# A change to a kernel

A Trainium2 kernel in raw Bass. Each change is traced through the code before it is run; then its result is given, and at the end why.

## The inputs

From the reference program:

~~~python
kernel_name = 'mk_prb_d1_jaxref_r8_b42707'
_drawn_inputs = setup_inputs
def setup_inputs(seed: int=0):
    np.random.seed(seed)
    _w = jnp.asarray
    def _L0_attn_setup():
        import jax, jax.numpy as jnp
        import numpy as np
        B, T, D, R = (4, 256, 128, 32)
        key = jax.random.key(seed)
        kx, ku = jax.random.split(key)
        x = jax.random.normal(kx, (B, T, D), dtype=jnp.float32)
        U = jax.random.normal(ku, (D, R), dtype=jnp.float32) * 0.05
        return {'x': x, 'U': U}
    _L0_attn_in = _L0_attn_setup()
    def _L0_ffn_setup():
        import jax, jax.numpy as jnp
        import numpy as np
        B, S, H = (4, 256, 128)
        E, K = (8, 2)
        I_R, I_S = (4 * H, 8 * H)
        CAP_FACTOR = 1.25
        SCALE = 1.0
        key = jax.random.key(seed)
        ks = jax.random.split(key, 9)
        std = 0.02
        return {'x': jax.random.normal(ks[0], (B, S, H), jnp.float32), 'router_w': std * jax.random.normal(ks[1], (E, H), jnp.float32), 'rg': std * jax.random.normal(ks[2], (E, H, I_R), jnp.float32), 'ru': std * jax.random.normal(ks[3], (E, H, I_R), jnp.float32), 'rd': std * jax.random.normal(ks[4], (E, I_R, H), jnp.float32), 'sg': std * jax.random.normal(ks[5], (H, I_S), jnp.float32), 'su': std * jax.random.normal(ks[6], (H, I_S), jnp.float32), 'sd': std * jax.random.normal(ks[7], (I_S, H), jnp.float32)}
    _L0_ffn_in = _L0_ffn_setup()
    _d = {'L0_attn_x': _L0_attn_in['x'], 'L0_attn_U': _L0_attn_in['U'], 'L0_ffn_router_w': _L0_ffn_in['router_w'], 'L0_ffn_rg': _L0_ffn_in['rg'], 'L0_ffn_ru': _L0_ffn_in['ru'], 'L0_ffn_rd': _L0_ffn_in['rd'], 'L0_ffn_sg': _L0_ffn_in['sg'], 'L0_ffn_su': _L0_ffn_in['su'], 'L0_ffn_sd': _L0_ffn_in['sd']}
    _x0 = _d['L0_attn_x']
    _d['L0_attn_x'] = jax.random.normal(jax.random.fold_in(jax.random.key(seed), 1), (4, 512, 128), dtype=_x0.dtype)
    del _x0
    return _d
def setup_inputs(seed=0):
    import zlib
    import numpy as np
    out = dict(_drawn_inputs(seed))
    spreads = {}
    factors = {'L0_attn_U': 8.0,
     'L0_ffn_router_w': 8.0,
     'L0_ffn_rg': 8.0,
     'L0_ffn_ru': 8.0,
     'L0_ffn_rd': 8.0,
     'L0_ffn_sg': 6.802,
     'L0_ffn_su': 6.762,
     'L0_ffn_sd': 6.765}
    for name, (base, spread) in spreads.items():
        noise = np.random.default_rng([zlib.crc32(name.encode()), seed]).standard_normal(out[name].shape)
        drawn = base * np.exp(spread * noise) if base else spread * noise
        out[name] = jnp.asarray(drawn.astype(out[name].dtype))
    for name, factor in factors.items():
        out[name] = (out[name] * factor).astype(out[name].dtype)
    return out
~~~

## The kernel

This version passes the check below. Parts that the changes do not touch are left out, as marked.

~~~python
from contextlib import ExitStack
import concourse.bass as bass
from concourse import mybir
ALU = mybir.AluOpType
ACT = mybir.ActivationFunctionType
AX_X = mybir.AxisListType.X
F32 = mybir.dt.float32
F32R = mybir.dt.float32r
BF16 = mybir.dt.bfloat16
I32 = mybir.dt.int32
P = 128
LN_EPS = 1e-5
# ... lines 13 to 15 left out
def moe_attention_kernel(nc, x_in, U_in, rw_in, rg_in, ru_in, rd_in, sg_in, su_in, sd_in, out):
    B, S, D = x_in.shape
    R = U_in.shape[1]
    E, _, IR = rg_in.shape
    IS = sg_in.shape[1]
    assert D == P and S == 512 and R == 32 and TOP_K == 2
# ... lines 22 to 26 left out
    CS = IS // P
# ... lines 28 to 35 left out
    RW = D + 2
# ... lines 37 to 40 left out
    NR = slice(3 * R, 3 * R + 4 * B)
    SPREAD = ()
    ORDER = [("block", b, c) for b in range(EARLY) for c in range(CS)]
# ... lines 44 to 47 left out
    ORDER += [("block", B - 1, c) for c in range(len(SPREAD), CS)]
# ... lines 49 to 61 left out
    def closing_chunk(job):
        kind, i = job
        return at[kind, i, (CS if kind == "block" else CR) - 1]
# ... lines 65 to 76 left out
    routed_dram = nc.dram_tensor("routed_dram", (2 * T, D), F32).ap()
# ... lines 78 to 80 left out
    with ExitStack() as ctx:
        def sb(name, shape, dt=F32):
            return ctx.enter_context(nc.sbuf_tensor(name, shape, dt))
        def sem(name):
            return ctx.enter_context(nc.semaphore(name))
        acc = sb("acc", [P, NT, D])
# ... lines 87 to 111 left out
        assert CAP % (2 * R) == 0 and (E - 1) * CAP < 256 * 2 * R
        slot0 = sb("slot0", [P, E, NT], BF16)
        half = sb("half", [P, 4 * B])
        rw_raw = sb("rw_raw", [E, D])
        U_raw = sb("U_raw", [P, R])
        UW_hi = sb("UW_hi", [P, 3 * R + E], F32R)
        UW_lo = sb("UW_lo", [P, 3 * R + E], F32R)
        U_hi, U_lo = [t[:, 0:3 * R].rearrange("p (j r) -> p j r", j=3) for t in (UW_hi, UW_lo)]
        rw_hi, rw_lo = [t[:, 3 * R:3 * R + E] for t in (UW_hi, UW_lo)]
# ... lines 121 to 155 left out
        sd = sb("sd", [P, CS, D])
# ... lines 157 to 165 left out
        rd_raw = sb("rd_raw", [P, 2, CR, D])
        def down_weights_of(e):
            s = e % RD
            if s < 2:
                return rd_hi[:, s, :, :], rd_lo[:, s, :, :]
            return rd_more[:, s - 2, 0, :, :], rd_more[:, s - 2, 1, :, :]
        xg = sb("xg", [P, XB, 3, RW])
        xgT_hi = sb("xgT_hi", [P, 2, CAP], F32R)
        xgT_lo = sb("xgT_lo", [P, 2, CAP], F32R)
        silu = sb("silu", [P, 2, S])
        hid_s = sb("hid_s", [P, CS, S])
        hid_hi = sb("hid_hi", [P, PARTS, S], F32R)
        hid_lo = sb("hid_lo", [P, PARTS, S], F32R)
        assert CS == 2 * TG and B % 2 == 0
        assert CS * D + 2 * CR * D <= T
        sd_hi, sd_lo = [t[:, 0:CS * D].rearrange("p (c d) -> p c d", c=CS) for t in (yL, yR)]
        rd_hi, rd_lo = [t[:, CS * D:CS * D + 2 * CR * D].rearrange("p (s c d) -> p s c d", s=2, c=CR)
                        for t in (yL, yR)]
        turned_out = sb("turned_out", [P, S])
        eo = sb("eo", [P, 2, 3, D])
        with ExitStack() as room:
            probs = room.enter_context(nc.sbuf_tensor("probs", [P, 2, TG, S], F32))
            ysq = room.enter_context(nc.sbuf_tensor("ysq", [P, S], F32))
            norm_parts = room.enter_context(nc.sbuf_tensor("norm_parts", [P, S], F32R))
            lgT = room.enter_context(nc.sbuf_tensor("lgT", [P, S], F32))
        with ExitStack() as room:
            ew_more = room.enter_context(nc.sbuf_tensor("ew_more", [P, 2, 2, 2, IR], F32R))
            rd_more = room.enter_context(nc.sbuf_tensor("rd_more", [P, 2, 2, CR, D], F32R))
        with ExitStack() as room:
            routed = room.enter_context(nc.sbuf_tensor("routed", [P, 2, NT, D], F32))
        bank = [ctx.enter_context(nc.psum_tensor(f"bank{i}", [P, 512], F32)) for i in range(8)]
        gate_b = [bank[0], bank[2]]
        up_ring = [bank[1], bank[3], bank[4]]
        down_b = [bank[4], bank[5]]
        sums_b = bank[5]
        turn_b = [bank[6], bank[7]]
        y_b = [bank[4], bank[6], bank[5], bank[7]]
        assert B * R == P
        norm_b = bank[6]
        first_down_b = down_b[1]
        LR = slice(3 * R, 3 * R + E)
# ... lines 207 to 212 stand in the diff
            return bank[FIRST_BANKS[q][0]] if q < FIRST else gate_b[(q - FIRST) % 2]
        def up_bank(q):
            return bank[FIRST_BANKS[q][1]] if q < FIRST else up_ring[(q - FIRST) % 3]
        rw_ps = turn_b[1][:, 2 * P:2 * P + E]
        assert 4 * E == P // B
        lg_ps = bank[0][:, :].rearrange("p (j g i) -> p j g i", j=TG, g=B)[:, :, :, 0:E]
        rank_cols = slice(NT * 2 * E, NT * 3 * E)
        rank_ps = bank[0][:, rank_cols].rearrange("p (e t) -> p e t", e=E)
        tot_ps = bank[0][:, NT * 3 * E:NT * 4 * E]
        x_in_s = [sem(f"x_loaded{g}") for g in range(B)]
        x_second_half = sem("x_second_half")
        rw_loaded, U_loaded = sem("rw_loaded"), sem("U_loaded")
        sw_loaded = [sem(f"sw_loaded{h}") for h in range(3)]
        sd_loaded = sem("sd_loaded")
        ew_loaded = [sem(f"ew_loaded{i}") for i in range(2)]
        rd_loaded = [sem(f"rd_loaded{i}") for i in range(2)]
        xg_loaded = [sem(f"xg_loaded{i}") for i in range(XB)]
        xg_padded = sem("xg_padded")
        slots_emptied = sem("slots_emptied")
        scattered = sem("scattered")
        eo_written = [sem(f"eo_written{i}") for i in range(2)]
        routed_loaded = [[sem(f"routed_loaded{k}{g}") for g in range(B)] for k in range(2)]
        row2_copied = sem("row2_copied")
        routed_zeroed = sem("routed_zeroed")
        out_written = sem("out_written")
        pool_step = sem("pool_step")
        ids_set, ident_set, consts = sem("ids_set"), sem("ident_set"), sem("consts")
        fill_set, fill_zeroed = sem("fill_set"), sem("fill_zeroed")
        ones_set, slot0_set = sem("ones_set"), sem("slot0_set")
        dve_step = sem("dve_step")
        ve_ready = sem("ve_ready")
        root_ready = sem("root_ready")
        rstd_ready, nmr_ready = sem("rstd_ready"), sem("nmr_ready")
        xn_ready = sem("xn_ready")
        xn_ready_act, xn_ready_pool = sem("xn_ready_act"), sem("xn_ready_pool")
        lgT_zeroed = sem("lgT_zeroed")
# ... lines 249 to 255 stand in the diff
        ysq_ready, n_done, nhi_ready = sem("ysq_ready"), sem("n_done"), sem("nhi_ready")
        norm_split, yL_ready = sem("norm_split"), sem("yL_ready")
        y_lo_s, first_yR = sem("y_lo_s"), sem("first_yR")
        e2_asked, e2_ready = sem("e2_asked"), sem("e2_ready")
        sel_ready, rank_done = sem("sel_ready"), sem("rank_done")
        pos_ready = sem("pos_ready")
        slots_ready = sem("slots_ready")
        score_done, prob_ready = sem("score_done"), sem("prob_ready")
        att_done, att_added = sem("att_done"), sem("att_added")
        sw_hi_s, sw_ready, sw_ready_dve = sem("sw_hi_s"), sem("sw_ready"), sem("sw_ready_dve")
        ew_hi_s, ew_split_dve, ew_split_pool = sem("ew_hi_s"), sem("ew_split_dve"), sem("ew_split_pool")
        rd_hi_s, rd_split_dve, rd_split_pool = sem("rd_hi_s"), sem("rd_split_dve"), sem("rd_split_pool")
        xg_turned, xg_hi_s, xg_ready = sem("xg_turned"), sem("xg_hi_s"), sem("xg_ready")
        gate_done, chunk_done = sem("gate_done"), sem("chunk_done")
        silu_ready, hid_ready = sem("silu_ready"), sem("hid_ready")
        first_down, end_down, turned = sem("first_down"), sem("end_down"), sem("turned")
        sd_hi_s, sd_split = sem("sd_hi_s"), sem("sd_split")
        hid_hi_s, hid_split, parts_used = sem("hid_hi_s"), sem("hid_split"), sem("parts_used")
        out_copied = sem("out_copied")
        block_added, eo_ready = sem("block_added"), sem("eo_ready")
        summed = sem("summed")
        def wait_expert_weights(engine, e):
            if e < DVE_WEIGHTS:
                engine.wait_ge(ew_split_dve, 2 * (e + 1))
            else:
                engine.wait_ge(ew_split_pool, e - DVE_WEIGHTS + 1)
        def wait_expert_down_weights(engine, e):
            if e < DVE_DOWN_WEIGHTS:
                engine.wait_ge(rd_split_dve, e + 1)
            else:
                engine.wait_ge(rd_split_pool, e - DVE_DOWN_WEIGHTS + 1)
        block = ctx.enter_context(nc.Block())
        @block.sync
        def _(sp):
            def load_expert_weights(e, s):
                sp.dma_start(ew_raw[:, s, 0, :], rg_in[e]).then_inc(ew_loaded[s], 16)
                sp.dma_start(ew_raw[:, s, 1, :], ru_in[e]).then_inc(ew_loaded[s], 16)
            def load_down(e, s):
# ... lines 294 to 322 left out
            sp.dma_start(sd[:, :, :], sd_in.rearrange("(c p) d -> p c d", p=P)).then_inc(sd_loaded, 16)
# ... lines 324 to 326 left out
            sp.wait_ge(sw_ready, CS // 2 - 1)
# ... lines 328 to 331 left out
            sp.dma_start(routed_dram.rearrange("(p a) d -> p a d", p=P),
                         fill[:, 2:RW].rearrange("p (o d) -> p o d", o=1).to_broadcast([P, 2 * T // P, D])
# ... lines 334 to 380 left out
        def _(pool):
# ... lines 382 to 413 left out
            G.memset(lgT[:, :], 0.0).then_inc(lgT_zeroed, 1)
# ... lines 415 to 479 left out
        def _(act):
# ... lines 481 to 494 left out
            def y_hi(g):
                cols = slice(S * g, S * g + S)
                C.copy(yL[0:3 * R, cols], y_source(g)[0:3 * R, :])
                C.copy(yR[0:3 * R, cols], y_source(g)[0:3 * R, :]).then_inc(y_hi_s, 1)
            def keep_y():
                act.wait_ge(y_done, 3)
                C.copy(y_kept[0:3 * R, :], y_b[2][0:3 * R, :]).then_inc(y_kept_s, 1)
            def square_y(g):
                own, copy = slice(R * g, R * g + R), slice(R * min(g, 2), R * min(g, 2) + R)
                if g == 2:
                    act.wait_ge(y_kept_s, 1)
                else:
                    act.wait_ge(y_done, g + 1)
                C.activation(ysq[own, :], y_source(g)[copy, :], ACT.Square).then_inc(ysq_ready, 1)
            def copy_logits(g):
                act.wait_ge(y_done, g + 1)
                C.copy(lgT[R * g:R * g + E, :], y_b[g][LR, :]).then_inc(lgT_copied, 1)
# ... lines 512 to 529 left out
            def silu_chunk(q):
                act.wait_ge(gate_done, q + 1)
                if q >= 2:
                    act.wait_ge(hid_ready, q - 1)
                n = width(q)
                C.activation(silu[:, q % 2, 0:n], gate_bank(q)[:, 0:n], ACT.Silu).then_inc(silu_ready, 1)
            def split_hi(q):
                w, n = nth_split[q], width(q)
                act.wait_ge(hid_ready, q + 1)
# ... lines 539 to 552 left out
                        act.wait_ge(att_done, 2 * B)
                C.copy(weights_of(e)[0][:, w, :], ew_raw[:, e % 2, w, :]).then_inc(ew_hi_s, 1)
            def round_down_weights(e):
                act.wait_ge(rd_loaded[e % 2], 16 * (e // 2 + 1))
                if e >= RD:
                    act.wait_ge(parts_used, nth_split[at["expert", e - RD, CR - 1]] + 1)
                elif e >= 2:
                    act.wait_ge(y_ready, B - 1)
                    act.wait_ge(lg_done, 1)
                C.copy(down_weights_of(e)[0], rd_raw[:, e % 2, :, :]).then_inc(rd_hi_s, 1)
            def slots_hi(e):
                act.wait_ge(xg_turned, e + 1)
                if e >= 2:
                    act.wait_ge(chunk_done, at["expert", e - 2, CR - 1] + 1)
                C.copy(xgT_hi[:, e % 2, :], turn_b[0][:, 0:CAP]).then_inc(xg_hi_s, 1)
            def round_shared(i):
                cols = slice(2 * P * i, 2 * P * (i + 1))
                act.wait_ge(sw_loaded[min(i, 2)], 32)
                C.copy(sw_hi[:, :, cols], sw_raw[:, :, cols]).then_inc(sw_hi_s, 1)
            root_of(PASSES[0])
            normalize(0)
            round_shared(0)
            turned_hi(0)
            round_shared(1)
            act.wait_ge(U_loaded, 16)
            for j in range(3):
                last = C.copy(U_hi[:, j, :], U_raw[:, :])
            last.then_inc(U_hi_s, 1)
            act.wait_ge(rw_turned, 1)
            C.copy(rw_hi, rw_ps).then_inc(rw_hi_s, 1)
            root_of(PASSES[1])
            silu_chunk(0)
            round_shared(2)
            normalize(1)
            silu_chunk(1)
            normalize(2)
            turned_hi(1)
            normalize(3)
            silu_chunk(2)
# ... lines 592 to 602 stand in the diff
            silu_chunk(5)
            square_y(2)
            square_y(3)
            y_hi(0)
            silu_chunk(6)
            silu_chunk(7)
            act.wait_ge(e2_asked, 1)
            C.activation(e2[:, :], m2[:, :], ACT.Exp)
            C.activation(th[:, :], m2[:, :], ACT.Tanh, scale=0.5).then_inc(e2_ready, 1)
            n_hi()
            y_hi(1)
            y_hi(2)
            n_left(0)
            first_n_right()
            exps(0, range(TG - 1))
            n_left(1)
            exps(0, [TG - 1])
            y_hi(3)
            exps(1)
            n_left(2)
            n_left(3)
            exps(2)
            round_weights(0, 0)
            round_weights(0, 1)
            act.wait_ge(sd_loaded, 16)
            exps(3)
            C.copy(sd_hi, sd[:, :, :]).then_inc(sd_hi_s, 1)
            for q in range(FIRST, len(ORDER)):
                kind, i, c = ORDER[q]
                if job_after(q) is not None:
                    copy_out(job_after(q))
                silu_chunk(q)
                if q == CLOSE:
                    copy_out(len(JOBS) - 1)
                if q - 1 in nth_split:
                    split_hi(q - 1)
                if kind == "block" and i == WIDE[0]:
                    if c == 0:
                        round_down_weights(0)
# ... lines 642 to 666 left out
        def _(dve):
# ... lines 668 to 680 left out
            for g in range(B):
                V.memset(half[R * g:R * g + R, 4 * g:4 * g + 4], -0.5)
                if g > 0:
                    V.memset(half[R * g:R * g + R, 0:4 * g], 0.0)
                if g < B - 1:
                    V.memset(half[R * g:R * g + R, 4 * g + 4:4 * B], 0.0)
# ... lines 687 to 731 left out
            def route_logits():
                dve.wait_ge(lg_done, 1)
# ... lines 734 to 745 left out
                then(V.tensor_tensor(key[:, :, :], z2[:, :, :], ids, ALU.add))
                then(V.tensor_reduce(i1, key[:, :, :], AX_X, ALU.min))
                mark(V.tensor_tensor(chosen[:, 0, :, :], ids, per_token(i1), ALU.is_equal))
            def route_next():
                settle()
                then(V.scalar_tensor_tensor(out=z2[:, :, :], in0=chosen[:, 0, :, :], scalar=-1000.0, in1=z[:, :, :],
                                            op0=ALU.mult, op1=ALU.add))
                V.tensor_reduce(m2[:, :], z2[:, :, :], AX_X, ALU.max).then_inc(e2_asked, 1)
                dve.wait_ge(e2_asked, 1)
                mark(V.tensor_tensor(key[:, :, :], z2[:, :, :], per_token(m2[:, :]), ALU.is_lt))
            def route_second():
                settle()
                then(V.scalar_tensor_tensor(out=z2[:, :, :], in0=key[:, :, :], scalar=float(E), in1=ids,
                                            op0=ALU.mult, op1=ALU.add))
                V.tensor_reduce(i2, z2[:, :, :], AX_X, ALU.min).then_inc(second_ready, 1)
            def route_chosen():
                dve.wait_ge(second_ready, 1)
                V.tensor_tensor(later[:, :], i1, i2, ALU.is_gt).then_inc(later_ready, 1)
                then(V.tensor_tensor(chosen[:, 1, :, :], ids, per_token(i2), ALU.is_equal))
                V.tensor_tensor(sel[:, :, :], chosen[:, 0, :, :], chosen[:, 1, :, :], ALU.add
                                ).then_inc(sel_ready, 1)
            def route_slots():
                flat = lambda a: a.rearrange("p e t -> p (e t)")
                dve.wait_ge(rank_done, 1)
                then(V.tensor_tensor_scan(flat(incl[:, :, :]), seg[:, :], tot_ps, 0.0, ALU.mult, ALU.add))
                V.tensor_tensor(pos[:, :, :], incl[:, :, :], rank_ps, ALU.add).then_inc(pos_ready, 1)
                dve.wait_ge(pos_ready, 1)
                every = pos[:, :, :].rearrange("p e t -> p t e").rearrange("p (o t) e -> p o t e", o=1)
                then(V.tensor_tensor(pick[:, :, :, :], chosen[:, :, :, :], every.to_broadcast([P, 2, NT, E]), ALU.mult))
                then(V.tensor_reduce(slot_f[:, :, :], pick[:, :, :, :], AX_X, ALU.add))
                dve.wait_ge(ends_ready, 1)
                then(V.tensor_tensor(over[:, :, :], slot_f[:, :, :], ends[:, :, :], ALU.is_ge))
                V.scalar_tensor_tensor(out=slot_i[:, :, :], in0=over[:, :, :], scalar=float(NO_SLOT),
                                       in1=slot_f[:, :, :], op0=ALU.mult, op1=ALU.max).then_inc(slots_ready, 1)
            def y_lo(g):
                cols = slice(S * g, S * g + S)
                ps = y_source(g)
                dve.wait_ge(y_hi_s, g + 1)
                V.tensor_tensor(yR[R:2 * R, cols], ps[R:2 * R, :], yL[R:2 * R, cols].bitcast(F32),
# ... lines 785 to 794 stand in the diff
                                       scalar=minus_lo[NR, 0:1], in1=norm_b[NR, :],
                                       op0=ALU.mult, op1=ALU.add).then_inc(norm_split, 1)
            def n_right(g):
                dve.wait_ge(norm_split, 1)
                V.tensor_scalar(yR[NR, S * g:S * g + S], norm_parts[NR, :].bitcast(F32),
                                first_two[g][NR, :], last_two[g][NR, :], ALU.mult, ALU.add
                                ).then_inc(y_ready, 1)
            def add_attention(b, h):
                dve.wait_ge(att_done, 2 * b + h + 1)
                o = down_b[h][:, 0:2 * (D + 1)].rearrange("p (r c) -> p r c", r=2)
                t = TG * b + 2 * h
                then(V.reciprocal(rden[:, t:t + 2], o[:, :, D]))
                for r in range(2):
                    last = V.scalar_tensor_tensor(out=acc[:, t + r, :], in0=o[:, r, 0:D],
                                                  scalar=rden[:, t + r:t + r + 1], in1=acc[:, t + r, :],
                                                  op0=ALU.mult, op1=ALU.add)
                last.then_inc(att_added, 1)
            def mult_chunk(q):
                kind, i, c = ORDER[q]
                n, up = width(q), up_bank(q)
                dve.wait_ge(silu_ready, q + 1)
                dve.wait_ge(chunk_done, q + 1)
                hid = up[:, 0:n] if q in nth_split else hid_s[:, c, :]
                V.tensor_tensor(hid, up[:, 0:n], silu[:, q % 2, 0:n], ALU.mult).then_inc(hid_ready, 1)
            def split_lo(q):
                w, n = nth_split[q], width(q)
                dve.wait_ge(hid_hi_s, w + 1)
                V.tensor_tensor(hid_lo[:, w % PARTS, 0:n], up_bank(q)[:, 0:n],
                                hid_hi[:, w % PARTS, 0:n].bitcast(F32), ALU.subtract).then_inc(hid_split, 1)
            def split_weights(e, w):
                dve.wait_ge(ew_hi_s, 2 * e + w + 1)
                hi, lo = weights_of(e)
                V.tensor_tensor(lo[:, w, :], ew_raw[:, e % 2, w, :], hi[:, w, :].bitcast(F32), ALU.subtract
                                ).then_inc(ew_split_dve, 1)
            def split_down_weights(e):
                dve.wait_ge(rd_hi_s, e + 1)
                hi, lo = down_weights_of(e)
                V.tensor_tensor(lo, rd_raw[:, e % 2, :, :], hi.bitcast(F32), ALU.subtract).then_inc(rd_split_dve, 1)
            def slots_lo(e):
# ... lines 834 to 836 left out
            def block_sum(b):
                if b == 0:
                    dve.wait_ge(first_down, 1)
                    source = first_down_b
# ... lines 841 to 846 left out
            def expert_out(e):
                dve.wait_ge(turned, JOBS.index(("expert", e)) + 1)
                if e >= 2:
                    dve.wait_ge(eo_written[e % 2], 48 * (e // 2))
                V.tensor_tensor(eo[:, e % 2, :, :], turn_b[1][:, 0:3 * D].rearrange("p (r d) -> p r d", r=3),
                                xg[:, e % XB, :, 0:1].to_broadcast([P, 3, D]), ALU.mult).then_inc(eo_ready, 1)
            def end_block_sum(h):
                dve.wait_ge(end_down, h + 1)
                t = TG * (B - 1) + 2 * h
                a = acc[:, t:t + 2, :].rearrange("p t d -> p (t d)")
                V.tensor_tensor(a, (turn_b[0], sums_b)[h][:, 0:2 * D], a, ALU.add).then_inc(block_added, 1)
            def add_routed(k, g):
                if g < B - 1:
                    dve.wait_ge(block_added, g + 1)
                dve.wait_ge(routed_loaded[k][g], 16)
                ts = slice(TG * g, TG * g + TG)
                V.tensor_tensor(acc[:, ts, :], routed[:, k, ts, :], acc[:, ts, :], ALU.add).then_inc(summed, 1)
            stats_of(0)
            variances_of(PASSES[0])
            rstd_of(PASSES[0])
            normalize(0)
            stats_of(1)
            stats_of(2)
            stats_of(3)
            turned_lo(0)
            variances_of(PASSES[1])
            rstd_of(PASSES[1])
            normalize(1)
            dve.wait_ge(rw_hi_s, 1)
            V.tensor_tensor(rw_lo, rw_ps, rw_hi.bitcast(F32), ALU.subtract).then_inc(rw_ready, 1)
            mult_chunk(0)
            third = slice(4 * P, 6 * P)
            dve.wait_ge(sw_hi_s, 3)
            V.tensor_tensor(sw_lo[:, :, third], sw_raw[:, :, third], sw_hi[:, :, third].bitcast(F32), ALU.subtract
                            ).then_inc(sw_ready_dve, 1)
            normalize(2)
            mult_chunk(1)
            normalize(3)
            turned_lo(1)
            turned_lo(2)
# ... lines 887 to 897 stand in the diff
            route_best()
# ... lines 899 to 907 stand in the diff
            y_lo(0)
            y_lo(1)
            n_right(1)
            y_lo(2)
            block_sum(0)
            dve.wait_ge(block_added, 1)
            y_lo(3)
            add_attention(0, 0)
            n_right(2)
            n_right(3)
            add_attention(0, 1)
            for b in range(1, B):
                add_attention(b, 0)
                add_attention(b, 1)
                if b == B - 2:
                    dve.wait_ge(sd_hi_s, 1)
                    V.tensor_tensor(sd_lo, sd[:, :, :], sd_hi.bitcast(F32), ALU.subtract).then_inc(sd_split, 1)
            for q in range(FIRST, len(ORDER)):
                kind, i, c = ORDER[q]
                if q == at["block", B - 1, 0]:
                    dve.wait_ge(block_added, 1)
                mult_chunk(q)
                if q - 1 in nth_split:
                    split_lo(q - 1)
                if q == CLOSE:
                    expert_out(E - 1)
                elif job_after(q) is not None:
                    of, n = JOBS[job_after(q)]
                    if of == "block":
                        block_sum(n)
                    else:
                        expert_out(n)
                if kind == "block" and i == WIDE[0]:
                    if c < 2:
                        split_weights(0, c)
                    elif c == 2:
                        split_down_weights(0)
                    elif c in (3, 4):
# ... lines 946 to 956 left out
                        split_down_weights(3)
                    elif c in (4, 5):
                        split_weights(4, c - 4)
                    elif c == 6:
                        slots_lo(0)
                elif kind == "expert" and c == 1 and i + 1 < E:
                    slots_lo(i + 1)
                elif kind == "block" and i == B - 1 and c >= CS - 3:
                    add_routed(0, c - (CS - 3))
            add_routed(0, B - 1)
            dve.wait_ge(summed, B)
            for g in range(B):
                add_routed(1, g)
            dve.wait_ge(summed, 2 * B)
            end_block_sum(0)
            end_block_sum(1)
        @block.tensor
        def _(pe):
            M = nc.tensor.matmul
            def parts(o, w_hi, w_lo, m_hi, m_lo):
                M(o, w_hi, m_hi, start=True, stop=False)
                M(o, w_hi, m_lo, start=False, stop=False)
                return M(o, w_lo, m_hi, start=False, stop=True)
            def warm(n):
                with pe.Fori(0, n, 5):
                    for _ in range(5):
                        M(bank[0][:, 0:P], ones_bf[:, :], ones_bf[:, :], start=True, stop=True)
            def turn(g):
                pe.wait_ge(xn_ready, g + 1)
                pe.wait_ge(xn_ready_act, g + 1)
                if g == 0:
                    pe.wait_ge(xn_ready_pool, 1)
                elif g == 1:
                    pe.wait_ge(rw_ready, 1)
                else:
                    pe.wait_ge(xnT_ready, g - 1)
                for j in range(TG):
                    last = nc.tensor.transpose(turn_b[g % 2][:, P * j:P * j + P], xn[:, TG * g + j, :],
# ... lines 995 to 1002 stand in the diff
                last.then_inc(lg_done, 1)
            def project(g):
                cols = slice(S * g, S * g + S)
                if g == 0:
                    pe.wait_ge(xnT_ready, 1)
                    pe.wait_ge(silu_ready, 3)
                elif g == 1:
                    pe.wait_ge(xnT_ready, 3)
                elif g == 2:
                    pe.wait_ge(hid_ready, 3)
                else:
                    pe.wait_ge(xnT_ready, 4)
                parts(y_b[g][0:3 * R + E, :], UW_hi[:, :], UW_lo[:, :], xnT_hi[:, cols], xnT_lo[:, cols]
                      ).then_inc(y_done, 1)
            def norms():
                pe.wait_ge(ysq_ready, B)
                M(norm_b[NR, :], half[:, :], ysq[:, :], start=True, stop=True).then_inc(n_done, 1)
            def scores(b):
                pe.wait_ge(y_lo_s, b + 1)
                pe.wait_ge(yL_ready, b + 1)
                if b == 0:
                    pe.wait_ge(first_yR, 1)
                else:
                    pe.wait_ge(y_ready, b)
                if b == 0:
                    pe.wait_ge(pos_ready, 1)
                for j in range(TG):
                    if b == 0:
                        pe.wait_ge(hid_ready, CS)
                    else:
                        pe.wait_ge(prob_ready, TG * (b - 1) + j + 1)
                    M(bank[j][:, :], yL[0:NR.stop, S * b + P * j:S * b + P * j + P],
                      yR[0:NR.stop, S * b:S * b + S], start=True, stop=True).then_inc(score_done, 1)
            def attend(b, h):
                pe.wait_ge(prob_ready, TG * (b + 1))
                if b >= 1:
                    pe.wait_ge(att_added, 2 * (b - 1) + h + 1)
                elif h == 0:
                    pe.wait_ge(y_lo_s, 1)
                else:
                    pe.wait_ge(block_added, 1)
                for i in range(2 * h, 2 * h + 2):
                    for j in range(TG):
                        last = M(down_b[h][:, (D + 1) * (i % 2):(D + 1) * (i % 2 + 1)],
                                 probs[:, b % 2, j, P * i:P * i + P], xn_ones[:, TG * b + j, :],
                                 start=(j == 0), stop=(j == TG - 1))
                last.then_inc(att_done, 1)
            def ranks():
                pe.wait_ge(sel_ready, 1)
                pe.wait_ge(slot0_set, 1)
                s = sel[:, :, :].rearrange("p t e -> p e t")
                M(rank_ps, tri[:, :], s, start=True, stop=False)
                M(rank_ps, ones_bf[0:1, :], slot0[0:1, :, :], start=False, stop=True)
                M(tot_ps.rearrange("p (e t) -> p e t", e=E), ones_bf[:, :], s, start=True, stop=True).then_inc(rank_done, 1)
            def up_chunk(q, w_hi, w_lo, m_hi, m_lo, between=None):
                n, up = width(q), up_bank(q)
                before = q - 3 if q < 5 else q - 1 if q == 5 else q - 2
                if q == 6:
                    pe.wait_ge(hid_ready, 4)
                elif q >= 3:
                    pe.wait_ge(silu_ready, before + 1)
                parts(gate_bank(q)[:, 0:n], w_hi(0), w_lo(0), m_hi, m_lo).then_inc(gate_done, 1)
                if between is not None:
# ... lines 1066 to 1072 stand in the diff
                elif q < FIRST + 2:
                    pe.wait_ge(hid_ready, FIRST)
                elif q == FIRST + 2:
                    pe.wait_ge(att_added, 2 * B - 1)
                elif q - 3 in nth_split:
                    pe.wait_ge(hid_split, nth_split[q - 3] + 1)
                else:
                    pe.wait_ge(hid_ready, q - 2)
                parts(up[:, 0:n], w_hi(1), w_lo(1), m_hi, m_lo).then_inc(chunk_done, 1)
            def first_chunk():
                w_hi, w_lo = sw_hi[:, :, 0:P], sw_lo[:, :, 0:P]
                m_hi, m_lo = xnT_hi[:, 0:S], xnT_lo[:, 0:S]
                gate, up = gate_bank(0)[:, :], up_bank(0)[:, :]
                pe.wait_ge(sw_hi_s, 1)
                pe.wait_ge(xnT_hi_s, 1)
                M(gate, w_hi[:, 0, :], m_hi, start=True, stop=False)
                M(up, w_hi[:, 1, :], m_hi, start=True, stop=False)
                pe.wait_ge(sw_ready, 1)
                M(gate, w_lo[:, 0, :], m_hi, start=False, stop=False)
                M(up, w_lo[:, 1, :], m_hi, start=False, stop=False)
                pe.wait_ge(xnT_ready, 1)
                M(gate, w_hi[:, 0, :], m_lo, start=False, stop=True).then_inc(gate_done, 1)
                M(up, w_hi[:, 1, :], m_lo, start=False, stop=True).then_inc(chunk_done, 1)
            def up_of_block(b, c, between=None):
                pe.wait_ge(xnT_ready, b + 1)
                if b == 0 and c // 2 == 2:
                    pe.wait_ge(sw_ready_dve, 1)
                elif b == 0:
                    pe.wait_ge(sw_ready, min(c // 2 + 1, 3))
                up_chunk(at["block", b, c], lambda m: sw_hi[:, m, P * c:P * c + P],
                         lambda m: sw_lo[:, m, P * c:P * c + P],
                         xnT_hi[:, S * b:S * b + S], xnT_lo[:, S * b:S * b + S], between)
            def down_tile(o, i, cs=range(CS)):
                for c in cs:
# ... lines 1107 to 1117 stand in the diff
            def down_end_block():
                b = B - 1
                first, second = turn_b[0], sums_b
                pe.wait_ge(xg_ready, E)
                pe.wait_ge(hid_ready, at["block", b, CS - 2])
                down_tile(first[:, 0:D], 0, range(CS - 2))
                pe.wait_ge(out_copied, len(JOBS))
                down_tile(second[:, 0:D], 2, range(CS - 2))
                pe.wait_ge(hid_ready, at["block", b, CS - 1] + 1)
                down_tile(first[:, 0:D], 0, range(CS - 2, CS))
                down_tile(first[:, D:2 * D], 1).then_inc(end_down, 1)
                down_tile(second[:, 0:D], 2, range(CS - 2, CS))
                down_tile(second[:, D:2 * D], 3).then_inc(end_down, 1)
            def down_chunk(q):
                kind, i, c = ORDER[q]
                w, n = nth_split[q], width(q)
                job = JOBS.index((kind, i))
                if kind == "block":
                    w_hi, w_lo, close = sd_hi[:, c, :], sd_lo[:, c, :], c == CS - 1
                    pe.wait_ge(sd_split, 1)
                else:
                    hi, lo = down_weights_of(i)
                    w_hi, w_lo, close = hi[:, c, :], lo[:, c, :], c == CR - 1
                    wait_expert_down_weights(pe, i)
                if job == 0 and c == 0:
                    pe.wait_ge(att_added, 2 * B)
                elif c == 0:
                    pe.wait_ge(out_copied, job)
                pe.wait_ge(hid_split, w + 1)
                M(sums_b[:, 0:n], w_hi, hid_hi[:, w % PARTS, 0:n], start=(c == 0), stop=False)
                M(sums_b[:, 0:n], w_hi, hid_lo[:, w % PARTS, 0:n], start=False, stop=False)
                M(sums_b[:, 0:n], w_lo, hid_hi[:, w % PARTS, 0:n], start=False, stop=close).then_inc(parts_used, 1)
            def turn_out(job):
                pe.wait_ge(out_copied, job + 1)
                if job == 0:
                    pe.wait_ge(y_ready, B - 1)
                else:
                    kind, i = JOBS[job - 1]
                    if kind == "block":
# ... lines 1157 to 1160 left out
                    last = nc.tensor.transpose(turn_b[1][:, P * i:P * i + P],
                                               turned_out[:, P * i:P * i + P], ident[:, :])
                last.then_inc(turned, 1)
            def turn_slots(e):
                pe.wait_ge(xg_loaded[e % XB], 32 * (e // XB + 1))
                if e == 0:
                    pe.wait_ge(y_ready, B - 1)
                else:
                    pe.wait_ge(xg_ready, e)
                for r in range(3):
                    last = nc.tensor.transpose(turn_b[0][:, P * r:P * r + P], xg[:, e % XB, r, 2:RW], ident[:, :])
                last.then_inc(xg_turned, 1)
            def up_of_expert(e, c):
                wait_expert_weights(pe, e)
                pe.wait_ge(xg_ready, e + 1)
                hi, lo = weights_of(e)
                up_chunk(at["expert", e, c], lambda m: hi[:, m, P * c:P * c + P],
                         lambda m: lo[:, m, P * c:P * c + P], xgT_hi[:, e % 2, :], xgT_lo[:, e % 2, :])
            pe.wait_ge(ones_set, 1)
            warm(WARMING)
            pe.wait_ge(consts, 1)
            turn(0)
            warm(10)
            first_chunk()
            pe.wait_ge(rw_loaded, 16)
            nc.tensor.transpose(rw_ps, rw_raw[:, :], ident[0:E, 0:E]).then_inc(rw_turned, 1)
            up_of_block(0, 1)
            up_of_block(0, 2)
            up_of_block(0, 3, between=lambda: turn(1))
            up_of_block(0, 4, between=lambda: turn(2))
            pe.wait_ge(rw_ready, 1)
            pe.wait_ge(U_ready, 1)
            project(0)
            turn(3)
            project(1)
            project(2)
            project(3)
            up_of_block(0, 5, between=turn_logits)
# ... lines 1199 to 1204 stand in the diff
            down_first_block([TG - 1])
            scores(1)
            attend(0, 0)
            attend(0, 1)
            attend(1, 0)
            scores(2)
            attend(1, 1)
            attend(2, 0)
            scores(3)
            attend(2, 1)
            attend(3, 0)
            attend(3, 1)
            for q in range(FIRST, len(ORDER)):
                kind, i, c = ORDER[q]
                if kind == "block":
                    up_of_block(i, c, (lambda: down_chunk(END)) if q == CLOSE else None)
                else:
                    up_of_expert(i, c)
                for p in chunks_down(q):
                    down_chunk(p)
                if q == CLOSE:
                    turn_out(len(JOBS) - 1)
                elif job_after(q) is not None:
                    turn_out(job_after(q))
                if (kind, i, c) == ("block", EARLY - 1, 5):
                    turn_slots(0)
                elif kind == "expert" and c == 0 and i + 1 < E:
                    turn_slots(i + 1)
            down_end_block()
_INS = ['L0_attn_x', 'L0_attn_U', 'L0_ffn_router_w', 'L0_ffn_rg', 'L0_ffn_ru', 'L0_ffn_rd',
        'L0_ffn_sg', 'L0_ffn_su', 'L0_ffn_sd']
_OUTS = [((4, 512, 128), 'float32')]
def kernel(**inputs):
    import numpy as _np
    import concourse.bacc as _bacc
    from concourse import mybir as _mybir
    from concourse.bass_utils import run_bass_kernel_spmd as _run
    nc = _bacc.Bacc("TRN2", target_bir_lowering=False, num_devices=1)
# ... lines 1243 to 1254 left out
~~~

## The check

Each version is built for the chip and then run in the instruction-level simulator with its race detector on. The run must end, and the outputs must be finite and agree with the reference within bounds. A version can fail by a data race, a semaphore race, a deadlock, NaN or inf, wrong values, a read of memory that it has not written, or a refusal by the build. The simulator fills memory that was never written with NaN and refuses most reads of bytes that still belong to an earlier tile.

## Change 1, to the kernel above

~~~diff
--- before.py
+++ after.py
@@ -207,6 +207,7 @@
         FIRST_BANKS = [(0, 1), (2, 3), (4, 5), (0, 1), (2, 3), (2, 3), (1, 5), (2, 3)]
         assert len(FIRST_BANKS) == FIRST
         y_kept = turned_out
+        BEGUN = 6
         def y_source(g):
             return y_kept if g == 2 else y_b[g]
         def gate_bank(q):
@@ -249,7 +250,7 @@
         rw_turned, rw_hi_s, rw_ready = sem("rw_turned"), sem("rw_hi_s"), sem("rw_ready")
         U_hi_s, U_ready = sem("U_hi_s"), sem("U_ready")
         xnT_turned, xnT_hi_s, xnT_ready = sem("xnT_turned"), sem("xnT_hi_s"), sem("xnT_ready")
-        lgT_copied, lgT_copied_dve, lg_done = sem("lgT_copied"), sem("lgT_copied_dve"), sem("lg_done")
+        lgT_copied, lg_done = sem("lgT_copied"), sem("lg_done")
         y_kept_s = sem("y_kept_s")
         second_ready, later_ready, ends_ready = sem("second_ready"), sem("later_ready"), sem("ends_ready")
         y_done, y_hi_s, y_ready = sem("y_done"), sem("y_hi_s"), sem("y_ready")
@@ -592,11 +593,13 @@
             silu_chunk(3)
             turned_hi(2)
             round_shared(3)
+            act.wait_ge(lgT_zeroed, 1)
+            copy_logits(0)
             turned_hi(3)
             silu_chunk(4)
-            act.wait_ge(lgT_zeroed, 1)
-            copy_logits(0)
             copy_logits(1)
+            copy_logits(2)
+            copy_logits(3)
             keep_y()
             square_y(0)
             square_y(1)
@@ -785,10 +788,6 @@
                                 ALU.subtract)
                 V.tensor_tensor(yL[2 * R:3 * R, cols], ps[2 * R:3 * R, :],
                                 yR[2 * R:3 * R, cols].bitcast(F32), ALU.subtract).then_inc(y_lo_s, 1)
-            def copy_logits(g):
-                dve.wait_ge(y_done, g + 1)
-                dve.wait_ge(lgT_zeroed, 1)
-                V.tensor_copy(lgT[R * g:R * g + E, :], y_b[g][LR, :]).then_inc(lgT_copied_dve, 1)
             def n_lo():
                 dve.wait_ge(nhi_ready, 1)
                 V.scalar_tensor_tensor(out=norm_parts[NR, :], in0=norm_parts[NR, :].bitcast(F32),
@@ -887,11 +886,9 @@
             mult_chunk(2)
             mult_chunk(3)
             turned_lo(3)
-            copy_logits(2)
             dve.wait_ge(rstd_ready, len(PASSES))
             then(V.tensor_tensor(std[:, :], ve[:, 0, :], rstd[:, 0, :], ALU.mult))
             mark(V.tensor_tensor(rms[:, :], std[:, :], rstd[:, 1, :], ALU.mult))
-            copy_logits(3)
             mult_chunk(4)
             settle()
             route_logits()
@@ -899,9 +896,9 @@
             route_first()
             mult_chunk(5)
             route_next()
+            mult_chunk(6)
             route_second()
             route_chosen()
-            mult_chunk(6)
             mult_chunk(7)
             route_slots()
             n_lo()
@@ -995,8 +992,7 @@
                                                ident[:, :])
                 last.then_inc(xnT_turned, 1)
             def turn_logits():
-                pe.wait_ge(lgT_copied, 2)
-                pe.wait_ge(lgT_copied_dve, 2)
+                pe.wait_ge(lgT_copied, B)
                 pe.wait_ge(silu_ready, 4)
                 for j in range(TG):
                     last = nc.tensor.transpose(bank[0][:, P * j:P * j + P], lgT[:, P * j:P * j + P], ident[:, :])
@@ -1066,7 +1062,6 @@
                     between()
                 if q == 6:
                     pe.wait_ge(y_kept_s, 1)
-                    pe.wait_ge(lgT_copied_dve, 1)
                 elif q < FIRST:
                     if q >= 3:
                         pe.wait_ge(hid_ready, before + 1)
@@ -1107,11 +1102,15 @@
                     last = M(o, hid_s[:, c, P * i:P * i + P], sd[:, c, :],
                              start=(c == 0), stop=(c == CS - 1))
                 return last
+            def begin_first_down():
+                pe.wait_ge(sd_loaded, 16)
+                pe.wait_ge(hid_ready, CS - 1)
+                down_tile(first_down_b[:, 0:D], 0, range(BEGUN))
             def down_first_block(tiles):
                 if 0 in tiles:
-                    pe.wait_ge(sd_loaded, 16)
                     pe.wait_ge(hid_ready, CS)
-                for i in tiles:
+                    down_tile(first_down_b[:, 0:D], 0, range(BEGUN, CS))
+                for i in tiles[1:] if 0 in tiles else tiles:
                     last = down_tile(first_down_b[:, D * i:D * i + D], i)
                 if TG - 1 in tiles:
                     last.then_inc(first_down, 1)
@@ -1199,6 +1198,7 @@
             up_of_block(0, 6)
             up_of_block(0, 7)
             norms()
+            begin_first_down()
             ranks()
             down_first_block(range(0, TG - 1))
             scores(0)
~~~

### Trace

1. The hunks in order.
 - `BEGUN = 6` is a new constant.
 - `lgT_copied_dve` is dropped as a semaphore.
 - ACT: `lgT_zeroed` wait and `copy_logits(0)` move before `turned_hi(3)` and `silu_chunk(4)`; `copy_logits(2)` and `(3)` are added after `(1)`. Banks 4, 6, 5, 7; buffer `lgT`.
 - DVE: `copy_logits` is deleted with both calls; `mult_chunk(6)` moves before `route_second`.
 - PE: `turn_logits` waits `lgT_copied >= B`; `up_chunk` at q == 6 loses `lgT_copied_dve >= 1`.
 - PE: `begin_first_down` is new, after `norms()`; `down_first_block` does only chunks 6, 7 of tile 0. Bank 5, `hid_s`, `sd`.

2. Names. ACT has its own `copy_logits`, incrementing `lgT_copied` once per call, four calls, so 4 = B is reachable. Every printed use of `lgT_copied_dve` (DVE increment, `turn_logits`, `up_chunk`) is removed. Omitted lines could hold another, which cannot be seen.

3. Does the early `copy_logits(0)` on ACT deadlock? It waits `y_done >= 1`, from `project(0)`. PE order: `up_of_block(0, 4, between=turn(2))`, `rw_ready`, `U_ready`, `project(0)` with `xnT_ready >= 1` and `silu_ready >= 3`, then `turn(3)`, `project(1)`.
 PE must first finish chunk 4. Its gate: q = 4, `before = 1`, so `silu_ready >= 2`. Its `between` is `turn(2)`, which waits `xnT_ready >= g - 1 = 1` and xn semaphores at 3. Its up: the lines after `between()` give, for q in 3..FIRST-1 except 6, `hid_ready >= before + 1`, here 2, from `mult_chunk(1)`. Chunk 3 likewise: `before = 0`, `hid_ready >= 1`, with `turn(1)` waiting `rw_ready`.
 ACT has by then issued `silu_chunk(3)`, `turned_hi(2)`, `round_shared(3)`. `silu_chunk(3)` needs gate_done 4 and `hid_ready >= 2`. Chunk 4 needs columns 512..639 of `sw_hi`, third 2 (c // 2 = 2), through `sw_ready_dve`, whose `sw_hi_s >= 3` comes from `round_shared(2)`, issued earlier. None of these needs `silu_chunk(4)` or `turned_hi(3)`. No cycle at `copy_logits(0)`.

4. Then `turned_hi(3)` needs `turn(3)`, which waits `xnT_ready >= 2`. That comes from `turned_lo(1)` on DVE, before `mult_chunk(2)`. `turn(3)` follows `project(0)`, not the copy, so it can run. `silu_chunk(4)` needs gate_done 5 and `hid_ready >= 3` (`mult_chunk(2)`, needing silu 3 and chunk_done 3). Open.

5. `copy_logits(1)` waits `y_done >= 2`: `project(1)` waits `xnT_ready >= 3` from `turned_lo(2)` after ACT's `turned_hi(2)`. Good. `copy_logits(2)` waits 3: `project(2)` waits `hid_ready >= 3`. `copy_logits(3)` waits 4: `project(3)` waits `xnT_ready >= 4`, from `turned_lo(3)` after `turned_hi(3)`; both precede on their queues. DVE reaches `turned_lo(3)` after `mult_chunk(3)`, which needs silu 4 and chunk_done 4, both available. ACT's `copy_logits(3)` waits on nothing later in ACT. PE then goes to `up_of_block(0, 5)`.

6. Chunk 5 on PE: `before = 4`, gate waits `silu_ready >= 5`; ACT's `silu_chunk(4)` precedes the copies. `between = turn_logits`: `lgT_copied >= 4`. ACT delivers it before `keep_y`. Up: `hid_ready >= 5`, `mult_chunk(4)`. DVE reaches `mult_chunk(4)` after `rstd_ready`, needing silu 5 and chunk_done 5. Then `route_logits` waits `lg_done`. All closes without a loop.

7. Bank reuse when copies move. y banks: y_b = 4, 6, 5, 7. Who overwrites each?
 - FIRST_BANKS: q2 (4, 5), q6 (1, 5), q5 (2, 3), q7 (2, 3). Bank 5 holds y 2 until chunk 6's up. Formerly q == 6 waited `y_kept_s >= 1` and `lgT_copied_dve >= 1`, the latter the DVE read of bank 5. Now the reader is ACT `copy_logits(2)`, before `keep_y`, whose `y_kept_s` is attached to a later ACT instruction. Does `y_kept_s` cover `copy_logits(2)`? The PSUM page states ScalarE's queue is strict FIFO, and its completion increments come in order on one engine. Moreover PE already waited `lgT_copied >= 4` in `turn_logits` (chunk 5, earlier on PE). All four copies increment it, and only they do so, so 4 means all have completed. Closed for bank 5.
 - Banks 4, 6, 7 keep their data through y_hi, y_lo, whose waits are unchanged.

8. Same-bank engine collisions. Formerly DVE read banks 5 and 7 in `copy_logits`; now ACT does. ACT reading bank 4 (`copy_logits(0)`) while PE writes: `project(0)` done, `project(1)` writes bank 6, 2 writes 5, 3 writes 7. `turn(3)` writes turn_b[1] = bank 7. `project(3)` writes 7 after `xnT_ready >= 4`, so after `turned_hi(3)` and `turned_lo(3)` read it. `copy_logits(3)` reads 7 after y_done 4; DVE has no read of 7 then, its `turned_lo(3)` preceding. `turn(2)` is in bank 6, and `project(1)` follows `xnT_ready >= 3`. Bank 4: chunk 2 gate is bank 4, read by `silu_chunk(2)`; `project(0)` waits silu 3. No new pairing.

9. `lgT` write order. `lgT_zeroed >= 1` is waited once on ACT before all four copies, so the memset is ordered. Partitions R*g .. R*g+E at starts 0, 32, 64, 96: legal. Source LR = 96..104 starts at 96, in the projected 104 rows. ACT reading partitions 96..103 and writing at 64 was already the form for g = 0, 1 with different output starts; ACT is allowed PSUM reads at any dtype. The room stack frees the `probs` space for `ew_more` and `routed`, and the `lgT` space for `rd_more`; those are later, `ew_more` gated by `att_done` and `rd_more` by `lg_done`. `round_down_weights` carries `lg_done` for `rd_more`, unaffected.

10. DVE reorder. `mult_chunk(6)` now follows `route_next`, before `route_second`. `route_next` ends in `mark(key)`, and `route_second` starts with `settle()`. Does `mult_chunk` disturb `then`/`mark`? Bodies of those helpers are in lines 668 to 680, left out; `mult_chunk` increments `hid_ready`, not `dve_step`, and `mult_chunk(5)` already sits between `route_first`'s `mark` and `route_next`'s `settle`. Mark then settle is plainly meant to allow work between them. Previously `route_second` directly followed `route_next`.
 `route_second` to `route_chosen` to `mult_chunk(7)`: `route_chosen` begins with `second_ready` and needs no settle.
 Deadlock? `mult_chunk(6)` needs silu 7 and chunk_done 7. ACT reaches `silu_chunk(6)` after `square_y(2)`, `(3)`, `y_hi(0)`; `silu_chunk(6)` waits gate_done 7 and `hid_ready >= 5`. Chunk 6 on PE: gate waits `hid_ready >= 4`, up `y_kept_s`. None needs `route_second` output. ACT's `e2_asked` wait comes after `silu_chunk(7)`, and `route_next` already increments it. `silu_chunk(7)` waits `hid_ready >= 6`, from `mult_chunk(5)`. Chunk 7 gate: `before = 5`, silu 6; up waits `hid_ready >= 6`. Closed.

11. `begin_first_down` is after `norms()`, before `ranks()`. `norms` waits `ysq_ready >= 4`, met by ACT before `silu_chunk(6)`. It waits `sd_loaded >= 16`, and `hid_ready >= 7`, so `mult_chunk(6)` and chunks 0..6 are all complete. `down_tile(first_down_b[:, 0:D], 0, range(6))` reads `hid_s` c = 0..5: written. The `hid_ready >= 7` also matters for bank 5: chunk 6 up is in bank 5, first_down_b = down_b[1] = bank 5. `mult_chunk(6)` reads bank 5; hid_ready 7 means it has completed. The first matmul with start=True into bank 5 is therefore ordered after that read. DVE runs single-queue in order and only it increments `hid_ready`, so 7 includes chunk 6. Good.

12. Accumulation: chunks 0..5 of tile 0 leave an open group in bank 5 cols 0..127; then `ranks()` writes bank 0 (`rank_ps`, `tot_ps`), no start in bank 5. `scores(0)` is later. Then `down_tile(..., range(6, 8))` has c = 6, 7, start False, stop at 7, adding onto set bits. Tiles 1, 2 then start their own groups, whose start clears bits, after tile 0 closed; data remain. `last` is bound in the loop for tiles 1..2; `range(0, 3)[1:]` is range(1, 3), `0 in tiles` true. In the call with `[TG - 1]`, 0 not in tiles, `tiles[1:] if 0 in tiles else tiles` gives [3]. `TG - 1 in tiles` increments `first_down`. Correct.

13. Another user of bank 5 in that window? y 2's readers use `y_kept` = turned_out. Does `square_y(2)` read it: yes, `y_source(2)`. `sums_b` and `down_b[1]` are later. DVE/ACT touch bank 5 between: `route_slots` reads bank 0; `y_lo(2)` reads `y_kept`. None. norm_b is bank 6, holding y 1! `norms` writes rows NR = 96..112 of bank 6, unchanged, and those rows hold logits of g = 1: `copy_logits(1)` completed before via `lgT_copied >= 4`. Previously `lgT_copied >= 2` covered it.

14. Deadlock by the earlier wait? `ranks` waits `sel_ready` after `mult_chunk(6)`; hid_ready 7 needs only `mult_chunk(6)`, before `route_second`. In the old DVE order it would also have been reached. `sd_loaded` wait: the SP load of `sd` stands after lines left out and before `sp.wait_ge(sw_ready, CS // 2 - 1)`; nothing earlier than `ranks` is needed by printed lines. Later SP work is behind it, unchanged. `xn` and `sd` are plain F32 in both forms, legal as before.

15. Remaining: bank 0 in `turn_logits`: `silu_ready >= 4` frees bank 0 (chunk 3 gate) unchanged. `n_lo`, `nhi_ready` follow unchanged. ACT's extra copies delay `keep_y`, whose wait y_done 3 is met. `hid_s` chunk 7 written while PE reads 0..5: disjoint slices.

16. Weighing. No fault found. The riskiest new access is the first matmul of `begin_first_down` into bank 5; `pe.wait_ge(hid_ready, CS - 1)` closes it against `mult_chunk(6)`, while `lgT_copied >= B` replaces the dropped wait against `copy_logits(2)`. The left-out helper bodies are the residual doubt. The forecast is a pass.

Verdict before the run: it passes the check (chance of passing: 88 in 100).

### Result

The version passed the check.

## Why change 1 passed

A near version failed with a data race:

~~~text
PsumBankConflict: PSUM bank conflict (core 0): DVE READ(bank5) and the earlier PE WRITE(bank5) both use PSUM bank 5, partitions 0-31, and nothing orders them: the earlier instruction is PE instruction #155 and engine DVE is only synchronized with PE instructions through #145.
Prior Instruction I-1724 :  PE Matmult out=[dt.float32@bank5_set:[[512, 128], [1, 128]]] in=[dt.float32@sd_set+256:[[1024, 128], [1, 128]], dt.float32@hid_s_set+1024:[[4096, 128], [1, 128]]] start_tensor_calc=False stop_tensor_calc=False tile_size=(128, 128) tile_position=(0, 0) 
[cut]
~~~

From that version to this one:

~~~diff
--- before.py
+++ after.py
@@ -208,5 +208,5 @@
         assert len(FIRST_BANKS) == FIRST
         y_kept = turned_out
-        BEGUN = 4
+        BEGUN = 6
         def y_source(g):
             return y_kept if g == 2 else y_b[g]
@@ -897,7 +897,7 @@
             mult_chunk(5)
             route_next()
+            mult_chunk(6)
             route_second()
             route_chosen()
-            mult_chunk(6)
             mult_chunk(7)
             route_slots()
@@ -1105,5 +1105,5 @@
             def begin_first_down():
                 pe.wait_ge(sd_loaded, 16)
-                pe.wait_ge(hid_ready, CS - 2)
+                pe.wait_ge(hid_ready, CS - 1)
                 down_tile(first_down_b[:, 0:D], 0, range(BEGUN))
             def down_first_block(tiles):
~~~

The easiest place to break is bank 5. Chunk 6's up product is there, since `FIRST_BANKS` gives `(1, 5)`, and `mult_chunk(6)` on DVE reads it. `first_down_b` is `down_b[1]`, the same bank, and `begin_first_down` now writes it before `ranks()`.

`pe.wait_ge(hid_ready, CS - 1)` keeps this right. CS is 8, so the wait is for 7. Among the printed lines only `mult_chunk` increments `hid_ready`, once per chunk, so 7 includes chunk 6 and its read is complete before PE writes.

The near version waited for `CS - 2`, which is 6. That covers `mult_chunk(5)` and leaves the chunk 6 read unordered. Its message shows this: a DVE read of bank 5 against PE's earlier write from `sd_set+256` and `hid_s_set+1024`, which is c = 2 of tile 0. The DVE instruction is not in the part of the message shown, but the printed code points to `mult_chunk(6)`: chunk 7's six matmuls, the one of `norms` and c = 0 to 2 make up the ten PE instructions #146 to #155, so #145 is the end of chunk 6, which is as far as the `chunk_done` wait of `mult_chunk(6)` reaches.

The rule, from the message and the PSUM page, is that two engines using one bank and quadrant must be ordered. The six `hid_s` slices read by `BEGUN = 6` are also covered by 7.

The dropped `lgT_copied_dve` waits are replaced by `pe.wait_ge(lgT_copied, B)`, earlier on PE than chunk 6.

The trace in hindsight. Step 11 decided it: it named chunk 6's read of bank 5 and closed it with `hid_ready >= 7`, the very wait that the near version had one too low. Step 7 closed the other removed wait through `lgT_copied >= 4`. One sentence of step 6 is false: `silu_chunk(4)` precedes only `copy_logits(1)` to `(3)`, since the change puts `copy_logits(0)` before it, as step 1 says. The conclusion of step 6 stands, because step 3 shows that `copy_logits(0)` does not wait on `silu_chunk(4)`.

Steps 2, 9, 10 and 14 rested partly on left-out lines: other uses of `lgT_copied_dve`, the shared space around `lgT`, the bodies of `then`, `mark` and `settle`, and the waits before the `sd` load. The pass settles these for the simulator only; a chip was not run.

To carry over. When a matmul group is started earlier in a PSUM bank that held another result, count the semaphore value that includes the last read of that old result, beyond the value that the group's own inputs need.
